# A change to a kernel

A Trainium2 kernel in raw Bass. Each change is traced through the code before it is run; then its result is given, and at the end why.

## The inputs

From the reference program:

~~~python
kernel_name = 'mk_metaformer_d1_conv_nchw1024_568e23'
~~~

The reference program's inputs, by name, type and shape:

~~~text
x: float32 [16, 1024, 12, 16]
L0_conv_cheb: float32 [3, 1024, 1024]
L0_conv_W1: float32 [12]
L0_conv_W2: float32 [16, 12]
L0_conv_W3: float32 [16]
L0_conv_bs: float32 [1, 1024, 1024]
L0_conv_Vs: float32 [1024, 1024]
L0_conv_U1: float32 [1024]
L0_conv_U2: float32 [16, 1024]
L0_conv_U3: float32 [16]
L0_conv_be: float32 [1, 12, 12]
L0_conv_Ve: float32 [12, 12]
L0_conv_Theta: float32 [3, 16, 16]
L0_ffn_W_base: float32 [1024, 1024]
L0_ffn_b_base: float32 [1024]
L0_ffn_gate_W: float32 [10, 1024]
L0_ffn_gate_b: float32 [10]
L0_ffn_lora_down: float32 [10, 4, 1024]
L0_ffn_lora_up: float32 [10, 1024, 4]
~~~

## The kernel

This version passes the check below. Parts that the changes do not touch are left out, as marked.

~~~python
import concourse.bass as bass
from concourse import mybir
from contextlib import ExitStack
B, N, T, F, K = 16, 1024, 12, 16, 3
P = 128
NT = N // P
C = T * F
HC = C // 2
HT = T // 2
KC = K * C
EXP, RANK = 10, 4
GC = EXP + EXP * RANK
# ... lines 13 to 16 left out
X_UP, K_UP = 256.0, 256.0
Y_UP = 32.0
V_UP, SIG_UP = 4096.0, 16384.0
CH_UP = 8192.0
W_UP, Z_UP = 4096.0, 256.0
def metaformer_program(nc, a, out):
    f32, f16, i32, u32 = mybir.dt.float32, mybir.dt.float16, mybir.dt.int32, mybir.dt.uint32
    ALU, ACT, AX = mybir.AluOpType, mybir.ActivationFunctionType, mybir.AxisListType
    ABSMAX = bass.bass_isa.ReduceOp.absmax
    def wait(eng, sem, value):
        if not (isinstance(value, int) and value <= 0):
            eng.wait_ge(sem, value)
    y_d = nc.dram_tensor("y_scratch", (B, P, NT, 2, KC), f16).ap()
    lr_d = nc.dram_tensor("lr_scratch", (B, 48, 2, N), f16).ap()
    x2_d = nc.dram_tensor("x2_scratch", (B, N, C), f32).ap()
# ... lines 32 to 35 left out
    with root:
        def make(stack):
            def sb(name, shape, dt=f32):
                return stack.enter_context(nc.sbuf_tensor(name, shape, dt))
            def ps(name, shape, dt=f32):
                return stack.enter_context(nc.psum_tensor(name, shape, dt))
# ... lines 42 to 53 stand in the diff
            for _ in range(3):
                link(nc.vector.scalar_tensor_tensor(half, guess, -0.5, guess, ALU.mult, ALU.mult))
                link(nc.vector.tensor_tensor(half, half, v, ALU.mult))
                link(nc.vector.scalar_tensor_tensor(guess, half, 1.5, guess, ALU.add, ALU.mult))
        NEWTON = 12
# ... lines 59 to 61 left out
        p2 = rsb("p2", [P, 8])
        rp2 = rsb("rp2", [P, 8])
        fac = rsb("fac", [P, 8])
        s_rootc = rsem("s_rootc")
        THETA, W1, W2, W3, VS, CHEB, WB, GD = range(8)
        mid = ExitStack()
        with mid:
            msb, mps, msem = make(mid)
            cheb = msb("cheb", [P, K, NT, N])
            vt = msb("vt_split", [P, 2, NT, N], f16)
            with ExitStack() as st:
                sb, ps, sem = make(st)
                amax = sb("amax", [P, 8])
                am_all = sb("am_all", [P, 8])
                vmax = sb("vmax", [P, NT])
# ... lines 77 to 85 left out
                thr = sb("thr", [HC, K, F])
                w2r = sb("w2r", [HC, 48])
                w3r = sb("w3r", [HC, 1])
                iw = sb("iw", [T, 16])
# ... lines 90 to 93 left out
                xr = sb("xr", [HC, 2, N])
                junk = sb("junk", [HC, N], f16)
                sm = sb("sm", [HC, 2, 2])
                sm2 = sb("sm2", [HC, 2])
                nmean = sb("nmean", [HC, 2])
# ... lines 99 to 103 left out
                rs = sb("rs", [HC, 2])
                nmr = sb("nmr", [HC, 2])
# ... lines 106 to 109 left out
                xt = sb("xt", [HC, 2, 2, 2, N], f16)
# ... lines 111 to 118 left out
                etr = sb("etr", [T, 2, HT, F])
                er = sb("er", [HC, 2, 16])
                kf = sb("kf", [HC, 2, K, T, F])
                kx = sb("kx", [HC, 2, 2, 2, KC], f16)
                klf = sb("klf", [HC, 2, P])
                kl = sb("kl", [HC, 2, 2, 2, P], f16)
                mh = sb("mh", [112, 512], f16)
                lrt = sb("lrt", [112, N], f16)
                yt = sb("yt", [P, 2, 2, KC], f16)
                p_y = ps("p_y", [P, 2, 2, 512])
                p_t = ps("p_t", [P, 2, 512])
                p_s = ps("p_s", [P, 512])
                p_e = ps("p_e", [P, 512])
# ... lines 132 to 143 left out
                with nc.Block() as block:
                    @block.sync
                    def _(sp):
                        sp.dma_start(xf[:, 0], x_b[0]).then_inc(s_x[0], 16)
                        sp.dma_start(ua[:, :, :], a["ua"].rearrange("(t p) c -> p t c", p=P)).then_inc(s["c"], 16)
                        for dst, src in ((ident, "ident"), (lrm, "lrm"), (sel_t, "sel_t"), (sel_u3, "sel_u3"), (sel_f, "sel_f"),
                                         (thr, "thr"), (w2r, "w2r"), (w3r, "w3r"), (iw, "iw"), (be, "be"), (vet, "vet")):
                            d = dst[:, :, :] if len(dst.shape) == 3 else dst[:, :]
                            sp.dma_start(d, a[src]).then_inc(s["c"], 16)
                        sp.dma_start(xf[:, 1], x_b[1]).then_inc(s_x[1], 16)
                        def step(i, par, p, load):
                            if load:
                                sp.wait_ge(s["tr"], 4 * i)
                                sp.dma_start(xf[:, 1 - par], x_b[i + 1]).then_inc(s_x[1 - par], 16)
                            if p is not None:
                                sp.wait_ge(s["lrl"], 2 * p + 2)
                                for g in range(2):
                                    sp.dma_start(lr_d[p, :, g], lrt[64 * g:64 * g + 48, :]).then_inc(s["lrst"], 16)
                                for t in range(NT):
                                    sp.wait_ge(s["yl"], 8 * p + t + 1)
                                    sp.dma_start(y_d[p, :, t], yt[:, t % 2, :, :]).then_inc(s_yst[t % 2], 16)
                        step(1, 1, 0, True)
                        with sp.Fori(1, B // 2 - 1) as d:
                            step(2 * d, 0, 2 * d - 1, True)
                            step(2 * d + 1, 1, 2 * d, True)
                        step(B - 2, 0, B - 3, True)
                        step(B - 1, 1, B - 2, False)
                        step(None, 0, B - 1, False)
                        sp.wait_ge(s["lrst"], 32 * B)
                        for h in range(2):
                            sp.wait_ge(s_yst[h], 16 * B * NT // 2)
                    @block.gpsimd
                    def _(pool):
                        nc.gpsimd.memset(ones[:, :], 1.0 / N).then_inc(s_rootc, 1)
                        nc.gpsimd.memset(amax[:, :], 0.0).then_inc(s_rootc, 1)
# ... lines 179 to 199 stand in the diff
                            x_low(2 * d + 1, 1)
                            pool.wait_ge(s["wmax"], d)
                            pool.dma_start(wstage[:, :], a["wt"].rearrange("(t p) o -> t p o", p=P)[d + 1]).then_inc(s["w"], 16)
                        x_low(B - 2, 0)
# ... lines 204 to 207 left out
                        nc.gpsimd.partition_all_reduce(am_all[:, CHEB:8], amax[:, CHEB:8], P, ABSMAX).then_inc(s["allC"], 1)
                    @block.vector
                    def _(dve):
                        def linker(sem_):
                            count = [0]
                            def link(ins):
                                count[0] += 1
                                ins.then_inc(sem_, 1)
                                dve.wait_ge(sem_, count[0])
                            return link
                        def powers(link, lo, hi):
                            link(nc.vector.tensor_scalar(am_all[:, lo:hi], am_all[:, lo:hi], 1e-30, None, ALU.max))
                            link(nc.vector.tensor_scalar(p2[:, lo:hi].bitcast(u32), am_all[:, lo:hi].bitcast(u32), 0x7F800000,
                                                         None, ALU.bitwise_and))
                            link(nc.vector.reciprocal(rp2[:, lo:hi], p2[:, lo:hi]))
                        dve.wait_ge(s["c"], 16 * 12)
                        dve.wait_ge(s_rootc, 5)
                        nc.vector.tensor_reduce(amax[0:HC, THETA:THETA + 1], thr[:, :, :], AX.XY, ALU.max,
                                                apply_absolute_value=True).then_inc(s["aA"], 1)
                        nc.vector.tensor_copy(amax[0:T, W1:W1 + 1], iw[:, 12:13]).then_inc(s["aA"], 1)
                        nc.vector.tensor_reduce(amax[0:HC, W2:W2 + 1], w2r[:, :], AX.X, ALU.max,
                                                apply_absolute_value=True).then_inc(s["aA"], 1)
                        nc.vector.tensor_copy(amax[0:HC, W3:W3 + 1], w3r[:, :]).then_inc(s["aA"], 1)
                        dve.wait_ge(s["uas"], 1)
                        nc.vector.tensor_scalar(uas[:, :], p_s[0:HC, 0:18], float(N), None, ALU.mult).then_inc(s["uasc"], 1)
                        dve.wait_ge(s["allA"], 1)
                        link = linker(s["pA"])
# ... lines 235 to 242 left out
                        def lr_low(p, h):
                            if p is None:
                                return
                            dve.wait_ge(s["lrh"], 2 * p + h + 1)
                            wait(dve, s["lrst"], 32 * p)
                            nc.vector.scalar_tensor_tensor(lrt[:, 512 * h:512 * h + 512], p_t[0:112, h, :], 1.0 / (X_UP * K_UP),
                                                           mh[:, :], ALU.mult, ALU.subtract).then_inc(s["lrl"], 1)
                        def y_low(p, t):
                            if p is None:
                                return
                            dve.wait_ge(s["yh"], 8 * p + t + 1)
                            nc.vector.scalar_tensor_tensor(
                                yt[:, t % 2, 1, :].rearrange("p (h c) -> p h c", h=2), p_y[:, t % 2, :, 0:KC // 2],
                                Y_UP / (X_UP * K_UP), yt[:, t % 2, 0, :].rearrange("p (h c) -> p h c", h=2),
                                ALU.mult, ALU.subtract).then_inc(s["yl"], 1)
                        def tables(part, d):
                            if part == 1:
                                dve.wait_ge(s["cheb"], 16 * K)
                                nc.vector.tensor_reduce(chmax[:, bass.ts(d, 1)], cheb[:, :, :, :].rearrange("p k t j -> p (k t j)")
                                                        [:, bass.ts(d, K * NT * N // 8)], AX.X, ALU.max,
                                                        apply_absolute_value=True).then_inc(s["chmax"], 1)
                            else:
# ... lines 265 to 296 stand in the diff
                                                    ALU.mult).then_inc(s["qs"], 1)
# ... lines 298 to 374 stand in the diff
                        dve.wait_ge(s["chmax"], 8)
                        nc.vector.tensor_reduce(amax[:, CHEB:CHEB + 1], chmax[:, :], AX.X, ALU.max).then_inc(s["aC"], 1)
                        dve.wait_ge(s["wmax"], 8)
                        nc.vector.tensor_reduce(amax[:, WB:WB + 1], wmax[:, :], AX.X, ALU.max).then_inc(s["aC"], 1)
                        dve.wait_ge(s["allC"], 1)
                        link = linker(s["pC"])
                        powers(link, CHEB, 8)
                        link(nc.vector.tensor_scalar(fac[:, 2:3], rp2[:, CHEB:CHEB + 1], CH_UP, None, ALU.mult))
                        link(nc.vector.scalar_tensor_tensor(fac[:, 3:4], p2[:, CHEB:CHEB + 1], 1.0 / (CH_UP * Y_UP),
                                                            p2[:, THETA:THETA + 1], ALU.mult, ALU.mult))
                    @block.scalar
                    def _(act):
                        def lr_high(p, h):
                            if p is None:
                                return
                            act.wait_ge(s["lr"], 2 * p + h + 1)
                            wait(act, s["lrl"], 2 * p + h)
                            nc.scalar.activation(mh[:, :], p_t[0:112, h, :], ACT.Copy, scale=lrm[0:112, 0:1]).then_inc(s["lrh"], 1)
                        def y_high(p, t):
                            if p is None:
                                return
                            act.wait_ge(s["y"], 8 * p + t + 1)
                            wait(act, s_yst[t % 2], 64 * p + 16 * (t // 2))
# ... lines 398 to 451 stand in the diff
                    def _(pe):
                        def lr(p, pp, h):
                            n = 0
                            for half in range(2):
                                for w, m in ((0, 0), (0, 1), (1, 0)):
                                    last = nc.tensor.matmul(p_t[:, h, :], kl[:, pp, w, half, :], xt[:, pp, m, half, 512 * h:512 * h + 512],
                                                            start=(n == 0), stop=(n == 5))
                                    n += 1
                            last.then_inc(s["lr"], 1)
                        def y(p, pp, t):
                            if p is None:
                                return
                            wait(pe, s["yl"], 8 * p + t - 1)
                            n = 0
                            for half in range(2):
                                for w, m in ((0, 0), (0, 1), (1, 0)):
                                    for c in range(2):
                                        last = nc.tensor.matmul(p_y[:, t % 2, c, 0:KC // 2], xt[:, pp, w, half, t * P:(t + 1) * P],
                                                                kx[:, pp, m, half, c * (KC // 2):(c + 1) * (KC // 2)],
                                                                start=(n == 0), stop=(n == 5))
                                    n += 1
                            last.then_inc(s["y"], 1)
                        def transposes(i, par, r):
                            if r >= 2:
                                pe.wait_ge(s["cp"], 4 * i + r - 1)
                            h, q = r // 2, r % 2
                            for t in range(4):
# ... lines 479 to 484 stand in the diff
                                if isinstance(i, int):
                                    pe.wait_ge(s_x[par], 16 * (i // 2) + 16)
                                else:
                                    pe.wait_ge(s_x[par], 16 * d + 16)
                                if p is not None:
# ... lines 490 to 495 stand in the diff
                                        last = nc.tensor.matmul(p_s[0:HC, 64 * h:64 * h + 18], xf[:, par, t, h * HC:(h + 1) * HC], ua[:, t, :],
                                                                start=(t == 0), stop=(t == NT - 1))
                                last.then_inc(s["q"], 1)
                                transposes(i, par, 2)
                                transposes(i, par, 3)
                            if p is not None:
                                pe.wait_ge(s["kll"], p + 1)
                                pe.wait_ge(s["xtl"], p + 1)
                                if i is not None:
                                    pe.wait_ge(s["cp"], 4 * i + 3)
                                lr(p, pp, 0)
                                if i is not None:
# ... lines 508 to 515 stand in the diff
                                for h in range(2):
                                    nc.tensor.matmul(p_e[0:F, 0:T], qs[:, h, 0:F], sel_u3[:, h, :], start=(h == 0), stop=(h == 1))
# ... lines 518 to 540 stand in the diff
                        for t in range(NT):
                            last = nc.tensor.matmul(p_s[0:HC, 0:18], ones[:, 0:HC], ua[:, t, :], start=(t == 0), stop=(t == NT - 1))
                        last.then_inc(s["uas"], 1)
# ... lines 544 to 546 left out
            with ExitStack() as st:
                sb, ps, sem = make(st)
                bst = sb("bs_tile", [P, 2, NT, P])
                lr = sb("lr", [P, 2, N], f16)
                z = sb("z", [P, NT, P])
                sig = sb("sig", [P, 2, 2, NT, P], f16)
                et2 = sb("e_t", [P, N])
# ... lines 554 to 602 left out
                with nc.Block() as block:
                    @block.sync
                    def _(sp):
                        def load_lr(b):
                            sp.dma_start(lr[0:48, :, :], lr_d[b]).then_inc(s_lr, 16)
                        def load_bs(j):
                            sp.dma_start(bst[:, j % 2], a["bs"][j % NT]).then_inc(s_bs[j % 2], 16)
                        def store(b, j):
                            wait(sp, s_x2, 8 * b + j + 1)
                            sp.dma_start(x2_b[b, :, j], x2t[:, j % 2]).then_inc(s_st[j % 2], 16)
                        def begin():
                            sp.wait_ge(s_lrpad, 1)
# ... lines 615 to 617 left out
                        def slot(b, j, first, last):
# ... lines 619 to 621 left out
                            if more:
                                wait(sp, s_z, 16 * b + 2 * j + 2)
# ... lines 624 to 821 left out
        with ExitStack() as st:
# ... lines 823 to 879 left out
            with nc.Block() as block:
# ... lines 881 to 939 left out
                        def link(ins):
                            links[0] += 1
                            ins.then_inc(s["f"], 1)
                            dve.wait_ge(s["f"], links[0])
# ... lines 944 to 1028 left out
                def _(act):
                    def prepare():
                        act.wait_ge(s["f"], 1)
                        act.wait_ge(s["c"], 16 * 5)
                        nc.scalar.activation(gx[:, 0], gst[:, :, :], ACT.Copy, scale=fc[:, 1:2]).then_inc(s["gh"], 1)
                    def w_high(lo, hi):
                        for t in range(lo, hi):
                            act.wait_ge(s_w[t // 4], 16)
                            nc.scalar.activation(wx[:, 0, t], wst[:, t], ACT.Copy, scale=fc[:, 0:1]).then_inc(s["wh"], 1)
                    def step(g, par, pg):
                        peeled = isinstance(g, int) and g == 0
                        def evac(t):
                            wait(act, s["o"], 8 * pg + t + 1)
                            wait(act, s_out[t % 4], 32 * pg + 16 * (t // 4))
                            nc.scalar.activation(ob[:, t % 4, :], p_o[:, t % 4, 0:TOK], ACT.Copy, scale=fc[:, 2:3]).then_inc(s["oev"], 1)
                        def z_high(h):
# ... lines 1045 to 1048 left out
                            nc.scalar.activation(zx[:, par, 0, 4 * h:4 * h + 4], zc[:, 4 * h:4 * h + 4], ACT.Copy, scale=Z_UP).then_inc(s["zh"], 1)
# ... lines 1050 to 1055 left out
                        if g is not None:
                            act.wait_ge(s["xc"], g + 1)
                            wait(act, s["sqs"], g)
                            nc.scalar.activation(sq3[:, :, :], zc[:, :, :], ACT.Square).then_inc(s["sq"], 1)
# ... lines 1060 to 1075 left out
                def _(pe):
                    def step(g, par, pg):
                        def gate():
                            pe.wait_ge(s["zl"], 2 * pg + 2)
                            for q in range(TG):
                                for c in range(NT):
                                    for w, m in ((0, 0), (0, 1), (1, 0)):
                                        last = nc.tensor.matmul(p_g[0:HC, q, 0:GC], zx[:, 1 - par, w, c, q * HC:(q + 1) * HC], gx[:, m, c],
                                                                start=(c == 0 and w == 0 and m == 0), stop=(c == NT - 1 and w == 1))
                            last.then_inc(s["gate"], 1)
                        def base(t):
                            wait(pe, s["oev"], 8 * pg + t - 3)
                            for c in range(NT):
                                for w, m in ((0, 0), (0, 1), (1, 0)):
                                    nc.tensor.matmul(p_o[:, t % 4, 0:TOK], wx[:, w, c, t * P:(t + 1) * P], zx[:, 1 - par, m, c],
                                                     start=(c == 0 and w == 0 and m == 0), stop=False)
                        def lora(t):
                            nc.tensor.matmul(p_o[:, t % 4, 0:TOK], upt[:, t * P:(t + 1) * P], hwt[:, :], start=False,
                                             stop=True).then_inc(s["o"], 1)
                        if pg is not None:
                            if isinstance(pg, int) and pg == 0:
                                pe.wait_ge(s["gl"], 1)
                            gate()
                            if isinstance(pg, int) and pg == 0:
                                pe.wait_ge(s["upl"], 1)
                                pe.wait_ge(s["wl"], NT)
                            base(0)
                        if g is not None:
                            pe.wait_ge(s["sum"], g + 1)
                            nc.tensor.matmul(p_m[:, 0:TOK], ones[:, :], sums3[:, :], start=True, stop=True).then_inc(s["mean"], 1)
                        if pg is not None:
                            base(1)
                            pe.wait_ge(s["hw"], pg + 1)
                            wait(pe, s["hwt"], pg)
                            for q in range(TG):
                                last = nc.tensor.transpose(p_h[:, q * HC:(q + 1) * HC], hw[:, q, :], ident[0:HC, 0:HC])
                            last.then_inc(s["hwtr"], 1)
                            base(2)
# ... lines 1114 to 1125 stand in the diff
                    pairs(pe, step, lambda: None)
def kernel(**inputs):
    import numpy as np
    import concourse.bacc as _bacc
# ... lines 1130 to 1134 left out
    sel_u3 = np.zeros((T, F, T), f4)
    for t in range(T):
        sel_u3[t, :, t] = g["U3"]
    lay = {
        "x": g["x"],
        "cheb": g["cheb"].reshape(K, NT, P, N).transpose(2, 0, 1, 3),
        "bs": g["bs"][0].reshape(NT, P, NT, P).transpose(2, 1, 0, 3),
        "vst": g["Vs"].T,
        "ua": np.concatenate([g["U2"].T, g["U1"][:, None], np.zeros((N, 1), f4)], 1),
# ... lines 1144 to 1146 left out
        "thr": np.tile(g["Theta"].transpose(1, 0, 2), (HT, 1, 1)),
        "w2r": np.tile(W2t, (HT, 4)),
        "w3r": np.tile(g["W3"][:, None], (HT, 1)),
# ... lines 1150 to 1172 left out
~~~

## The check

Each version is built for the chip and then run in the instruction-level simulator with its race detector on. The run must end, and the outputs must be finite and agree with the reference within bounds. A version can fail by a data race, a semaphore race, a deadlock, NaN or inf, wrong values, a read of memory that it has not written, or a refusal by the build. The simulator fills memory that was never written with NaN and refuses most reads of bytes that still belong to an earlier tile. The race detector takes semaphore waits and drains, with what follows from them, as order. Queue order serves between TensorE's matmuls and transposes, except in the row-tile case below; on another engine it does not order a compute instruction's write after an earlier compute instruction's read, whatever the distance. It also counts as data races, when nothing orders them, two engines on one PSUM bank and 32-partition quadrant, reads included; two matmuls from different row tiles of one tiling mode into one bank and quadrant; and two Pool instructions in which different Q7 cores both read or both write the same 16 partitions, the cores being counted from each operand's start partition. A wait on an engine's compute instruction covers its earlier compute instructions. Most reads of SBUF or PSUM bytes last written under another tensor's name are refused, padding included.

## Change 1, to the kernel above

~~~diff
--- before.py
+++ after.py
@@ -42,12 +42,15 @@
             def sem(name):
                 return stack.enter_context(nc.semaphore(name))
             return sb, ps, sem
-        def newton_rsqrt(dve, var, scale, v, bits, guess, half, chain, base, eps):
-            k = [base]
+        def newton_rsqrt(dve, var, scale, v, bits, guess, half, chain, base, eps, between=()):
+            k, n = [base], [0]
             def link(ins):
-                k[0] = k[0] + 1
+                k[0], n[0] = k[0] + 1, n[0] + 1
                 ins.then_inc(chain, 1)
                 dve.wait_ge(chain, k[0])
+                for after, work in between:
+                    if after == n[0]:
+                        work()
             link(nc.vector.tensor_scalar(v, var, scale, eps, ALU.mult, ALU.add))
             link(nc.vector.tensor_scalar(bits.bitcast(u32), v.bitcast(u32), 1, None, ALU.logical_shift_right))
             link(nc.vector.tensor_scalar(guess.bitcast(i32), bits.bitcast(i32), -1.0, 1597463007.0, ALU.mult, ALU.add))
@@ -179,21 +182,21 @@
                         nc.gpsimd.memset(klf[:, :, :], 0.0).then_inc(s_rootc, 1)
                         nc.gpsimd.memset(rg[:, :], 0.0).then_inc(s_rootc, 1)
                         nc.gpsimd.memset(sgt[:, :], 0.0).then_inc(s_rootc, 1)
-                        pool.dma_start(cheb[:, 1], a["vst"].rearrange("(t p) n -> p t n", p=P)).then_inc(s["vs"], 16)
                         pool.wait_ge(s["aA"], 4)
                         nc.gpsimd.partition_all_reduce(am_all[:, 0:4], amax[:, 0:4], P, ABSMAX).then_inc(s["allA"], 1)
+                        pool.dma_start(cheb[:, 1], a["vst"].rearrange("(t p) n -> p t n", p=P)).then_inc(s["vs"], 16)
                         for k in (0, 2):
                             pool.dma_start(cheb[:, k], a["cheb"][:, k]).then_inc(s["cheb"], 16)
                         pool.dma_start(gstage[:, :, :], a["gt"].rearrange("(t p) e -> p t e", p=P)).then_inc(s["gd"], 16)
-                        pool.wait_ge(s["aB"], 1)
-                        nc.gpsimd.partition_all_reduce(am_all[:, VS:VS + 1], amax[:, VS:VS + 1], P, ABSMAX).then_inc(s["allB"], 1)
                         pool.dma_start(wstage[:, :], a["wt"][P:2 * P, :]).then_inc(s["w"], 16)
                         def x_low(i, par):
                             pool.wait_ge(s["xth"], i + 1)
                             nc.gpsimd.tensor_tensor(xt[:, par, 1], xr[:, :, :], xt[:, par, 0], ALU.subtract).then_inc(s["xtl"], 1)
                         x_low(0, 0)
+                        pool.wait_ge(s["aB"], 1)
+                        nc.gpsimd.partition_all_reduce(am_all[:, VS:VS + 1], amax[:, VS:VS + 1], P, ABSMAX).then_inc(s["allB"], 1)
                         x_low(1, 1)
-                        pool.wait_ge(s["vl"], 1)
+                        pool.wait_ge(s["vl"], NT)
                         pool.dma_start(cheb[:, 1], a["cheb"][:, 1]).then_inc(s["cheb"], 16)
                         with pool.Fori(1, B // 2 - 1) as d:
                             x_low(2 * d, 0)
@@ -265,32 +268,79 @@
                                 dve.wait_ge(s["w"], 16 * NT if isinstance(d, int) else 16 * d)
                                 nc.vector.tensor_reduce(wmax[:, bass.ts(d, 1)], wstage[:, :], AX.X, ALU.max,
                                                         apply_absolute_value=True).then_inc(s["wmax"], 1)
+                        def vs_max(lo, hi):
+                            for t in range(lo, hi):
+                                if t == 0:
+                                    dve.wait_ge(s["vs"], 16)
+                                nc.vector.tensor_reduce(vmax[:, t:t + 1], cheb[:, 1, t, :], AX.X, ALU.max,
+                                                        apply_absolute_value=True).then_inc(s["vmax"], 1)
+                        def vs_scale():
+                            dve.wait_ge(s["vmax"], NT)
+                            nc.vector.tensor_reduce(amax[:, VS:VS + 1], vmax[:, :], AX.X, ALU.max).then_inc(s["aB"], 1)
+                            dve.wait_ge(s["allB"], 1)
+                            link = linker(s["pB"])
+                            powers(link, VS, VS + 1)
+                            link(nc.vector.tensor_scalar(fac[:, 1:2], p2[:, VS:VS + 1], 1.0 / (V_UP * SIG_UP), None, ALU.mult))
+                            link(nc.vector.tensor_scalar(fac[:, 4:5], rp2[:, VS:VS + 1], V_UP, None, ALU.mult))
+                        def v_low(t):
+                            dve.wait_ge(s["vh"], t + 1)
+                            nc.vector.scalar_tensor_tensor(vt[:, 1, t, :], cheb[:, 1, t, :], fac[:, 4:5], vt[:, 0, t, :],
+                                                           ALU.mult, ALU.subtract).then_inc(s["vl"], 1)
+                        def factors(p, pp):
+                            dve.wait_ge(s["erep"], p + 1)
+                            nc.vector.tensor_copy(er[:, :, :], p_e[0:HC, 64:96].rearrange("p (h u) -> p h u", h=2)).then_inc(s["er"], 1)
+                            dve.wait_ge(s["er"], p + 1)
+                            wait(dve, s["klh"], p)
+                            wait(dve, s["kll"], p)
+                            for h in range(2):
+                                nc.vector.tensor_scalar(klf[:, h, 0:48], w2r[:, :], er[:, h, 12:13], None, ALU.mult).then_inc(s["klf"], 1)
+                            nc.vector.tensor_scalar(klf[:, :, 64:112].rearrange("p h (g u) -> p h g u", g=4),
+                                                    er[:, :, 0:12].unsqueeze(2).broadcast_to([HC, 2, 4, T]),
+                                                    w3r[:, 0:1], None, ALU.mult).then_inc(s["klf"], 1)
+                            wait(dve, s["kh"], p)
+                            wait(dve, s["kl"], p)
+                            for h in range(2):
+                                nc.vector.tensor_tensor(kf[:, h], er[:, h, 0:12].unsqueeze(1).unsqueeze(3).broadcast_to([HC, K, T, F]),
+                                                        thr[:, :, :].unsqueeze(2).broadcast_to([HC, K, T, F]), ALU.mult).then_inc(s["kf"], 1)
+                            dve.wait_ge(s["klh"], p + 1)
+                            nc.vector.scalar_tensor_tensor(kl[:, pp, 1], klf[:, :, :], K_UP, kl[:, pp, 0], ALU.mult,
+                                                           ALU.subtract).then_inc(s["kll"], 1)
+                            dve.wait_ge(s["kh"], p + 1)
+                            nc.vector.scalar_tensor_tensor(kx[:, pp, 1], kf[:, :, :, :, :].rearrange("p h k u o -> p h (k u o)"), K_UP,
+                                                           kx[:, pp, 0], ALU.mult, ALU.subtract).then_inc(s["kl"], 1)
                         def step(i, par, p, d):
-                            if i is not None:
-                                dve.wait_ge(s["cp"], 4 * i + 4)
-                                nc.vector.tensor_reduce(sm2[:, :], sm[:, :, :], AX.X, ALU.add).then_inc(s["sm2"], 1)
-                                dve.wait_ge(s["sm2"], i + 1)
-                                wait(dve, s["sq"], 2 * i)
-                                nc.vector.tensor_scalar(nmean[:, :], sm2[:, :], -1.0 / N, None, ALU.mult).then_inc(s["nmean"], 1)
+                            first = isinstance(i, int) and i == 0
+                            second = isinstance(i, int) and i == 1
+                            if p is not None:
+                                factors(p, 1 - par)
                             if i is None:
                                 lr_low(p, 0)
                                 y_low(p, 0)
                                 lr_low(p, 1)
-                                for t in range(1, NT):
+                                y_low(p, 1)
+                                tables(1, 0)
+                                y_low(p, 2)
+                                y_low(p, 3)
+                                tables(0, 0)
+                                for t in range(4, NT):
                                     y_low(p, t)
-                                tables(0, 0)
-                                tables(1, 0)
                                 return
+                            dve.wait_ge(s["cp"], 4 * i + 4)
+                            nc.vector.tensor_reduce(sm2[:, :], sm[:, :, :], AX.X, ALU.add).then_inc(s["sm2"], 1)
+                            dve.wait_ge(s["sm2"], i + 1)
+                            wait(dve, s["sq"], 2 * i)
+                            nc.vector.tensor_scalar(nmean[:, :], sm2[:, :], -1.0 / N, None, ALU.mult).then_inc(s["nmean"], 1)
+                            y_low(p, 0)
                             dve.wait_ge(s["sq"], 2 * i + 2)
                             newton_rsqrt(dve, ss[:, :], 1.0 / N, nv[:, :], nb[:, :], ng[:, :], nh[:, :], s["newt"],
-                                         NEWTON * i, 1e-6)
+                                         NEWTON * i, 1e-6, ((3, lambda: y_low(p, 1)), (9, lambda: y_low(p, 2))))
                             nc.vector.tensor_scalar(rs[:, :], ng[:, :], X_UP, None, ALU.mult).then_inc(s["rs"], 1)
-                            dve.wait_ge(s["rs"], i + 1)
-                            nc.vector.tensor_tensor(nmr[:, :], nmean[:, :], rs[:, :], ALU.mult).then_inc(s["nmr"], 1)
                             dve.wait_ge(s["q"], i + 1)
                             for h in range(2):
                                 nc.vector.scalar_tensor_tensor(qt[:, h, :], uas[:, :], nmean[:, h:h + 1], p_s[0:HC, 64 * h:64 * h + 18],
                                                                ALU.mult, ALU.add).then_inc(s["qt"], 1)
+                            dve.wait_ge(s["rs"], i + 1)
+                            nc.vector.tensor_tensor(nmr[:, :], nmean[:, :], rs[:, :], ALU.mult).then_inc(s["nmr"], 1)
                             dve.wait_ge(s["qt"], 2 * i + 2)
                             wait(dve, s["rg"], i)
                             nc.vector.tensor_tensor(qs[:, :, :], qt[:, :, :], ng[:, :].unsqueeze(2).broadcast_to([HC, 2, 18]),
@@ -298,77 +348,49 @@
                             dve.wait_ge(s["qs"], i + 1)
                             nc.vector.tensor_tensor(dg[:, :, :], sel_f[:, :].unsqueeze(1).broadcast_to([HC, 2, F]),
                                                     qs[:, :, 16:17].broadcast_to([HC, 2, F]), ALU.mult).then_inc(s["dg"], 1)
-                            lr_low(p, 0)
-                            y_low(p, 0)
-                            lr_low(p, 1)
-                            y_low(p, 1)
+                            y_low(p, 3)
+                            if first:
+                                vs_max(0, 4)
                             dve.wait_ge(s["rg"], i + 1)
                             wait(dve, s["prod"], i)
                             nc.vector.tensor_copy(rg[:, 0:32].rearrange("p (a t) -> p a t", a=2)[:, :, 0:T],
                                                   p_e[0:F, 0:32].rearrange("p (a t) -> p a t", a=2)[:, :, 0:T]).then_inc(s["rgs"], 1)
+                            lr_low(p, 0)
+                            y_low(p, 4)
                             dve.wait_ge(s["nmr"], i + 1)
                             for h in range(2):
                                 nc.vector.tensor_scalar(xr[:, h, :], xr[:, h, :], rs[:, h:h + 1], nmr[:, h:h + 1],
                                                         ALU.mult, ALU.add).then_inc(s["v"], 1)
-                            y_low(p, 2)
                             dve.wait_ge(s["prod"], i + 1)
                             wait(dve, s["tanh"], i)
                             nc.vector.tensor_tensor(zt[:, :], p_e[0:T, 32:32 + T], be[:, :], ALU.add).then_inc(s["zt"], 1)
+                            lr_low(p, 1)
+                            y_low(p, 5)
+                            if first:
+                                vs_max(4, NT)
                             dve.wait_ge(s["tanh"], i + 1)
                             wait(dve, s["el"], i)
                             nc.vector.tensor_scalar(sgt[:, 0:T], tht[:, :], 0.5, 0.5, ALU.mult, ALU.add).then_inc(s["sg"], 1)
-                            y_low(p, 3)
+                            y_low(p, 6)
                             dve.wait_ge(s["el"], i + 1)
                             wait(dve, s["eex"], i)
                             nc.vector.tensor_reduce(emx[:, :], p_e[0:T, 48:48 + T], AX.X, ALU.max, negate=True).then_inc(s["emx"], 1)
-                            y_low(p, 4)
+                            if first:
+                                vs_scale()
+                            elif not second:
+                                tables(par, d)
                             dve.wait_ge(s["eex"], i + 1)
                             nc.vector.reciprocal(erc[:, :], esm[:, :]).then_inc(s["erc"], 1)
+                            y_low(p, 7)
                             dve.wait_ge(s["erc"], i + 1)
                             nc.vector.tensor_scalar(et[:, :], eex[:, :], erc[:, 0:1], None, ALU.mult).then_inc(s["et"], 1)
                             dve.wait_ge(s["et"], i + 1)
                             wait(dve, s["erep"], i)
                             nc.vector.tensor_copy(etr[:, :, :, :].rearrange("p h t f -> p (h t) f"),
                                                   et[:, :].unsqueeze(2).broadcast_to([T, T, F])).then_inc(s["etr"], 1)
-                            y_low(p, 5)
-                            dve.wait_ge(s["erep"], i + 1)
-                            nc.vector.tensor_copy(er[:, :, :], p_e[0:HC, 64:96].rearrange("p (h u) -> p h u", h=2)).then_inc(s["er"], 1)
-                            dve.wait_ge(s["er"], i + 1)
-                            wait(dve, s["klh"], i)
-                            wait(dve, s["kll"], i)
-                            for h in range(2):
-                                nc.vector.tensor_scalar(klf[:, h, 0:48], w2r[:, :], er[:, h, 12:13], None, ALU.mult).then_inc(s["klf"], 1)
-                            nc.vector.tensor_scalar(klf[:, :, 64:112].rearrange("p h (g u) -> p h g u", g=4),
-                                                    er[:, :, 0:12].unsqueeze(2).broadcast_to([HC, 2, 4, T]),
-                                                    w3r[:, 0:1], None, ALU.mult).then_inc(s["klf"], 1)
-                            wait(dve, s["kh"], i)
-                            wait(dve, s["kl"], i)
-                            for h in range(2):
-                                nc.vector.tensor_tensor(kf[:, h], er[:, h, 0:12].unsqueeze(1).unsqueeze(3).broadcast_to([HC, K, T, F]),
-                                                        thr[:, :, :].unsqueeze(2).broadcast_to([HC, K, T, F]), ALU.mult).then_inc(s["kf"], 1)
-                            dve.wait_ge(s["klh"], i + 1)
-                            nc.vector.scalar_tensor_tensor(kl[:, par, 1], klf[:, :, :], K_UP, kl[:, par, 0], ALU.mult,
-                                                           ALU.subtract).then_inc(s["kll"], 1)
-                            y_low(p, 6)
-                            dve.wait_ge(s["kh"], i + 1)
-                            nc.vector.scalar_tensor_tensor(kx[:, par, 1], kf[:, :, :, :, :].rearrange("p h k u o -> p h (k u o)"), K_UP,
-                                                           kx[:, par, 0], ALU.mult, ALU.subtract).then_inc(s["kl"], 1)
-                            y_low(p, 7)
-                            if isinstance(i, int) and i == 0:
-                                dve.wait_ge(s["vs"], 16)
-                                nc.vector.tensor_reduce(amax[:, VS:VS + 1], cheb[:, 1], AX.XY, ALU.max,
-                                                        apply_absolute_value=True).then_inc(s["aB"], 1)
-                                dve.wait_ge(s["allB"], 1)
-                                link = linker(s["pB"])
-                                powers(link, VS, VS + 1)
-                                link(nc.vector.tensor_scalar(fac[:, 1:2], p2[:, VS:VS + 1], 1.0 / (V_UP * SIG_UP), None, ALU.mult))
-                                link(nc.vector.tensor_scalar(fac[:, 4:5], rp2[:, VS:VS + 1], V_UP, None, ALU.mult))
-                            elif isinstance(i, int):
-                                dve.wait_ge(s["vh"], 1)
-                                nc.vector.scalar_tensor_tensor(vt[:, 1], cheb[:, 1], fac[:, 4:5], vt[:, 0],
-                                                               ALU.mult, ALU.subtract).then_inc(s["vl"], 1)
-                            else:
-                                tables(par, d)
+                            if second:
+                                for t in range(NT):
+                                    v_low(t)
                         batch_steps(dve, step)
                         dve.wait_ge(s["gd"], 16)
                         nc.vector.tensor_reduce(amax[:, GD:GD + 1], gstage[:, :, :], AX.XY, ALU.max, apply_absolute_value=True).then_inc(s["aC"], 1)
@@ -398,54 +420,61 @@
                             nc.scalar.activation(yt[:, t % 2, 0, :].rearrange("p (h c) -> p h c", h=2),
                                                  p_y[:, t % 2, :, 0:KC // 2], ACT.Copy,
                                                  scale=Y_UP / (X_UP * K_UP)).then_inc(s["yh"], 1)
+                        def x_copy(i, r):
+                            act.wait_ge(s["tr"], 4 * i + r + 1)
+                            h, q = r // 2, r % 2
+                            nc.scalar.activation(xr[:, h, 512 * q:512 * q + 512], p_t[0:HC, q, :], ACT.Copy,
+                                                 accum_out=sm[:, h, q:q + 1]).then_inc(s["cp"], 1)
+                        def factors(p, pp):
+                            act.wait_ge(s["klf"], 3 * p + 3)
+                            nc.scalar.activation(kl[:, pp, 0], klf[:, :, :], ACT.Copy, scale=K_UP).then_inc(s["klh"], 1)
+                            act.wait_ge(s["kf"], 2 * p + 2)
+                            nc.scalar.activation(kx[:, pp, 0], kf[:, :, :, :, :].rearrange("p h k u o -> p h (k u o)"), ACT.Copy,
+                                                 scale=K_UP).then_inc(s["kh"], 1)
                         def step(i, par, p, d):
-                            if i is not None:
-                                wait(act, s["xtl"], i)
-                                for r in range(4):
-                                    act.wait_ge(s["tr"], 4 * i + r + 1)
-                                    h, q = r // 2, r % 2
-                                    nc.scalar.activation(xr[:, h, 512 * q:512 * q + 512], p_t[0:HC, q, :], ACT.Copy,
-                                                         accum_out=sm[:, h, q:q + 1]).then_inc(s["cp"], 1)
                             if i is None:
+                                factors(p, 1 - par)
                                 lr_high(p, 0)
                                 y_high(p, 0)
                                 lr_high(p, 1)
                                 for t in range(1, NT):
                                     y_high(p, t)
                                 return
+                            wait(act, s["xtl"], i)
+                            x_copy(i, 0)
+                            x_copy(i, 1)
+                            if p is not None:
+                                factors(p, 1 - par)
+                            x_copy(i, 2)
+                            x_copy(i, 3)
                             act.wait_ge(s["nmean"], i + 1)
                             for h in range(2):
                                 wait(act, s["sq"], 2 * i + h)
                                 nc.scalar.activation(junk[:, :], xr[:, h, :], ACT.Square, bias=nmean[:, h:h + 1],
                                                      accum_out=ss[:, h:h + 1]).then_inc(s["sq"], 1)
+                                y_high(p, h)
+                            y_high(p, 2)
                             lr_high(p, 0)
-                            y_high(p, 0)
+                            y_high(p, 3)
                             lr_high(p, 1)
-                            y_high(p, 1)
-                            y_high(p, 2)
+                            y_high(p, 4)
                             act.wait_ge(s["zt"], i + 1)
                             wait(act, s["sg"], i)
                             nc.scalar.activation(tht[:, :], zt[:, :], ACT.Tanh, scale=0.5).then_inc(s["tanh"], 1)
-                            y_high(p, 3)
-                            act.wait_ge(s["v"], 2 * i + 2)
-                            wait(act, s["y"], 8 * (i - 1))
-                            nc.scalar.activation(xt[:, par, 0], xr[:, :, :], ACT.Copy).then_inc(s["xth"], 1)
+                            y_high(p, 5)
+                            y_high(p, 6)
                             act.wait_ge(s["emx"], i + 1)
                             wait(act, s["et"], i)
                             nc.scalar.activation(eex[:, :], p_e[0:T, 48:48 + T], ACT.Exp, bias=emx[:, 0:1],
                                                  accum_out=esm[:, :]).then_inc(s["eex"], 1)
-                            y_high(p, 4)
-                            y_high(p, 5)
-                            act.wait_ge(s["klf"], 3 * i + 3)
-                            nc.scalar.activation(kl[:, par, 0], klf[:, :, :], ACT.Copy, scale=K_UP).then_inc(s["klh"], 1)
-                            act.wait_ge(s["kf"], 2 * i + 2)
-                            nc.scalar.activation(kx[:, par, 0], kf[:, :, :, :, :].rearrange("p h k u o -> p h (k u o)"), ACT.Copy,
-                                                 scale=K_UP).then_inc(s["kh"], 1)
-                            y_high(p, 6)
                             y_high(p, 7)
+                            act.wait_ge(s["v"], 2 * i + 2)
+                            wait(act, s["y"], 8 * (i - 1))
+                            nc.scalar.activation(xt[:, par, 0], xr[:, :, :], ACT.Copy).then_inc(s["xth"], 1)
                             if isinstance(i, int) and i == 1:
                                 act.wait_ge(s["pB"], 5)
-                                nc.scalar.activation(vt[:, 0], cheb[:, 1], ACT.Copy, scale=fac[:, 4:5]).then_inc(s["vh"], 1)
+                                for t in range(NT):
+                                    nc.scalar.activation(vt[:, 0, t, :], cheb[:, 1, t, :], ACT.Copy, scale=fac[:, 4:5]).then_inc(s["vh"], 1)
                         act.wait_ge(s["pA"], 10)
                         batch_steps(act, step)
                     @block.tensor
@@ -479,6 +508,12 @@
                                 last = nc.tensor.transpose(p_t[0:HC, q, t * P:(t + 1) * P],
                                                            xf[:, par, 4 * q + t, h * HC:(h + 1) * HC], ident[:, :])
                             last.then_inc(s["tr"], 1)
+                        def replicate(p):
+                            pe.wait_ge(s["etr"], p + 1)
+                            for h in range(2):
+                                last = nc.tensor.matmul(p_e[0:HC, 64 + 16 * h:64 + 16 * h + 16],
+                                                        etr[:, h].rearrange("p t f -> p (t f)"), iw[:, :], start=True, stop=True)
+                            last.then_inc(s["erep"], 1)
                         def step(i, par, p, d):
                             pp = 1 - par
                             if i is not None:
@@ -490,6 +525,9 @@
                                     wait(pe, s["lrl"], 2 * p)
                                 transposes(i, par, 0)
                                 transposes(i, par, 1)
+                            if p is not None:
+                                replicate(p)
+                            if i is not None:
                                 wait(pe, s["qt"], 2 * i)
                                 for h in range(2):
                                     for t in range(NT):
@@ -508,8 +546,8 @@
                                     pe.wait_ge(s["cp"], 4 * i + 4)
                                 lr(p, pp, 1)
                                 pe.wait_ge(s["kl"], p + 1)
-                            y(p, pp, 0)
-                            y(p, pp, 1)
+                            for t in range(5):
+                                y(p, pp, t)
                             if i is not None:
                                 pe.wait_ge(s["dg"], i + 1)
                                 wait(pe, s["er"], i)
@@ -518,23 +556,14 @@
                                 for h in range(2):
                                     last = nc.tensor.matmul(p_e[0:F, 16:16 + T], dg[:, h, :], sel_t[:, h, :], start=(h == 0), stop=(h == 1))
                                 last.then_inc(s["rg"], 1)
-                            y(p, pp, 2)
+                            y(p, pp, 5)
                             if i is not None:
                                 pe.wait_ge(s["rgs"], i + 1)
                                 nc.tensor.matmul(p_e[0:64, 32:32 + T], rg[:, 16:80], rg[:, 0:T], start=True, stop=True).then_inc(s["prod"], 1)
-                            y(p, pp, 3)
+                            y(p, pp, 6)
                             if i is not None:
                                 pe.wait_ge(s["sg"], i + 1)
                                 nc.tensor.matmul(p_e[0:64, 48:48 + T], sgt[:, :], vet[:, :], start=True, stop=True).then_inc(s["el"], 1)
-                            y(p, pp, 4)
-                            y(p, pp, 5)
-                            if i is not None:
-                                pe.wait_ge(s["etr"], i + 1)
-                                for h in range(2):
-                                    last = nc.tensor.matmul(p_e[0:HC, 64 + 16 * h:64 + 16 * h + 16],
-                                                            etr[:, h].rearrange("p t f -> p (t f)"), iw[:, :], start=True, stop=True)
-                                last.then_inc(s["erep"], 1)
-                            y(p, pp, 6)
                             y(p, pp, 7)
                         pe.wait_ge(s_rootc, 5)
                         pe.wait_ge(s["c"], 16 * 12)
@@ -1114,12 +1143,14 @@
                             pe.wait_ge(s["hwt"], pg + 1)
                             for t in range(3):
                                 lora(t)
+                            base(3)
                         if g is not None:
                             pe.wait_ge(s["sqs"], g + 1)
                             pe.wait_ge(s["xc"], g + 1)
                             nc.tensor.matmul(p_m[:, 0:TOK], ones[:, :], sqs3[:, :], start=True, stop=True).then_inc(s["var"], 1)
                         if pg is not None:
-                            for t in range(3, NT):
+                            lora(3)
+                            for t in range(4, NT):
                                 base(t)
                                 lora(t)
                     pe.wait_ge(s["init"], 3)
~~~

### Trace

1. The diff in order.
   - `newton_rsqrt` gains `between`, called after a given link.
   - Pool: the `vst` load moves behind allA, the VS reduce moves behind `x_low(0, 0)`, and the reload of `cheb[:, 1]` waits for vl at NT.
   - Vector: new `vs_max`, `vs_scale`, `v_low(t)` and `factors(p, pp)` (er, klf, kf, kl, kx moved into the next step). `y_low`, `lr_low` and `tables` are re-placed.
   - Scalar: new `x_copy` and `factors`, with `y_high` and `lr_high` re-placed.
   - TensorE: `replicate(p)` moves into the next step, `y` 0..4 run before the rg matmuls, and 5, 6, 7 follow singly.
   - Last phase: `base(3)` comes before the variance matmul.
   - The sync block is untouched.

2. Pool and the start. In step 0 Vector runs `vs_max(0, 4)`, `vs_max(4, NT)` and then `vs_scale()`, which waits allB. Pool reaches that reduce after `x_low(0, 0)`, which waits xth >= 1. Does Scalar reach xth without Vector passing allB? The xt copy waits v >= 2 and follows the exp, which waits emx >= 1. Vector issues both before `vs_scale()`. No cycle. The 8 increments of vmax match `wait_ge(s["vmax"], NT)`, and `vmax` is [P, 8] and wholly written before its reduce. The declaration of the vmax semaphore lies in left-out lines.

3. `cheb[:, 1]` reload. Pool waits vl >= 8; the last `v_low(7)` waits vh >= 8. All eight reads on each engine therefore precede the overwrite. The vs_max reads sit earlier on Vector, and a wait on an engine's compute instruction covers its earlier compute instructions.

4. `replicate(0)` in step 1. It waits etr >= 1 and writes `p_e[0:96, 64:96]`. Earlier p_e readers of step 0 are the exp (before et, before etr) and Vector's emx, both ordered. The next rg matmul waits er >= i. With i = 1, er reaches 1 in `factors(0)` on Vector, so the p_e copy is over before TensorE writes the bank again. Closed.

5. Factors in step 1. Vector writes klf (3 increments) and kf (2). Scalar waits klf >= 3 and kf >= 2, issues klh and kh, and Vector follows with kll and kl. Scalar reaches its `factors` after `x_copy(1, 0)` and `x_copy(1, 1)`, which need tr 5 and 6. TensorE gives those before `replicate(0)`. Then `x_copy` 2 and 3 need transposes 2 and 3, which wait cp >= 5 and 6, already given. cp reaches 8, nmean follows, and lr(0, ·) runs after kll >= 1, xtl >= 1 and cp 7 and 8. No block so far.

6. TensorE y in step 1, p = 0. `y(p, pp, t)` waits yl >= t - 1: t = 0, 1 pass; t = 2 needs yl 1, t = 3 needs 2, t = 4 needs 3. Vector supplies `y_low` 0 after nmean, 1 after link 3 and 2 after link 9. These need yh 1, 2, 3.

7. Can Scalar supply yh 3? Its order in step 1 is now: Square h = 0, `y_high(p, 0)`, Square h = 1, `y_high(p, 1)`, `y_high(p, 2)`, `lr_high(p, 0)`, `y_high(p, 3)`, `lr_high(p, 1)`. `y_high` waits `wait(act, s_yst[t % 2], 64 * p + 16 * (t // 2))`.
   - p = 0, t = 0 and t = 1: value 0, skipped.
   - p = 0, t = 2: s_yst[0] >= 16.

8. Who raises s_yst[0] to 16? Only sync's `sp.dma_start(y_d[p, :, t], yt[:, t % 2, :, :]).then_inc(s_yst[t % 2], 16)`, for t = 0 of p = 0. In front of it in the same queue stands `sp.wait_ge(s["lrl"], 2 * p + 2)`, that is lrl >= 2, ahead of the lr stores and of the t loop. So no y tile of batch 0 is stored before both `lr_low` calls of batch 0 have run.

9. Who raises lrl? `lr_low(0, 0)` waits lrh >= 1, and `lr_low(0, 1)` waits lrh >= 2. Each lrh increment comes from `lr_high`, which stands after `y_high(0, 2)` on Scalar. Both calls sit behind the instruction that waits for s_yst[0]. Scalar waits sync, sync waits Vector's lrl, and Vector's lrl waits Scalar's lrh.

10. Does an earlier increment spare it? In step 0 p is None, so neither `lr_high` nor `y_high` acts and s_yst is 0. Sync enters p = 0 with `step(1, 1, 0, True)`. Before the change, `lr_high` 0 and 1 both preceded `y_high` 2 on Scalar, and `lr_low` 0 and 1 preceded `y_low(p, 1)` on Vector, so lrl reached 2 before the first slot was reused. The two yt slots hold t = 0 and 1 only, and t = 2 is the first reuse, which is exactly the value that cannot arrive.

11. Vector's side agrees. It stops at `y_low(0, 2)` after link 9, waiting yh >= 3. TensorE stops at `y(0, pp, 4)`, waiting yl >= 3. Even a freely running Vector could not help, as lrh stays 0.

12. Remaining places, briefly. Moving nmr behind qt keeps its rs wait, and xr's update waits nmr. In the last phase `base(3)` waits oev >= 8*pg, which is the previous group's evacuations. It writes `p_o[:, 3]` with `start` on its own bank, and `lora(3)` closes it. Nothing fails there, and that phase is never reached.

13. Weighing. The new reads and copies up to batch 1 are ordered by printed waits. The Scalar, sync and Vector cycle at p = 0, t = 2 does not depend on timing: it needs an increment that follows itself. The forecast is that the run stops in step 1 with every engine waiting.

Verdict before the run: it deadlocks (chance of passing: 3 in 100).

### Result

The version deadlocked.

~~~text
DeadlockException: Deadlock detected!
simulate(): machine quiescent with 40 timeline(s) still parked — deadlock:
  core 0 I-1072: parked on SemWait { wait: SyncWait { sync_type: semaphore, id: 166, ant_name: Some("s1_ystore0"), wait_mode: sem_ge_imm, wait_value: Some(16), wait_reg: None }, receive_overhead_ns: 8 }
  core 0 I-1536: parked on SemWait { wait: SyncWait { sync_type: semaphore, id: 163, ant_name: Some("s1_yl"), wait_mode: sem_ge_imm, wait_value: Some(3), wait_reg: None }, receive_overhead_ns: 29 }
  core 0 I-361: parked on SemWait { wait: SyncWait { sync_type: semaphore, id: 155, ant_name: Some("s1_xth"), wait_mode: sem_ge_im
~~~

## Trying a fix

Steps 7 to 10 found it: `s1_ystore0` at 16 is Scalar's wait in `y_high(0, 2)`, and `s1_yl` at 3 is TensorE's in `y(0, pp, 4)`; the third entry is cut. A repair must free the y stores from both `lrl` increments; swapping `lr_high` alone leaves Vector's order blocking.

~~~diff
--- before.py
+++ after.py
@@ -160,10 +160,10 @@
                                 sp.dma_start(xf[:, 1 - par], x_b[i + 1]).then_inc(s_x[1 - par], 16)
                             if p is not None:
+                                for t in range(NT):
+                                    sp.wait_ge(s["yl"], 8 * p + t + 1)
+                                    sp.dma_start(y_d[p, :, t], yt[:, t % 2, :, :]).then_inc(s_yst[t % 2], 16)
                                 sp.wait_ge(s["lrl"], 2 * p + 2)
                                 for g in range(2):
                                     sp.dma_start(lr_d[p, :, g], lrt[64 * g:64 * g + 48, :]).then_inc(s["lrst"], 16)
-                                for t in range(NT):
-                                    sp.wait_ge(s["yl"], 8 * p + t + 1)
-                                    sp.dma_start(y_d[p, :, t], yt[:, t % 2, :, :]).then_inc(s_yst[t % 2], 16)
                         step(1, 1, 0, True)
                         with sp.Fori(1, B // 2 - 1) as d:
~~~

Each y store now needs only `yl`, so slot 0 is stored before `y_high(p, 2)` reuses it. The `lr` stores keep their `lrl` wait, and `lrst` still guards `lrt` until the next batch's `lr_low`, which follows `y_low(p, 7)`; no cycle arises there. Totals of `lrst` and `s_yst` are unchanged. The remaining risk is a fault hidden in the reordered steps or the last phase, whose evacuation order is left out; the printed waits look closed. Chance of passing: 86 in 100.

The patched version passed the check.

The run confirms that moving the `lrl` wait and both `lr_d` stores behind the tile loop breaks the cycle; it was not run on a chip. This cures the fault and keeps the whole change, which had not touched the sync block. It gives up issuing the `lr_d` stores before tiles 5 to 7; by the printed waits, directly after tile 4 would also serve. "Each y store now needs only `yl`" is too strong: `tr` and the previous batch's `lrl` wait stand ahead in the queue. "A repair must free the y stores from both `lrl` increments" is too strong as well: moving the `lr_high` and `lr_low` calls back ahead of the first slot reuse on both queues, as before the change, would also break this cycle, but it would take back a part of the change.

## Why change 1 failed

The rule comes from the code's own waits: a queue that frees ring slots must not wait, ahead of the freeing store, for work that follows the reuse of the slot. In the sync block the `lrl` wait stood before all stores of `yt`.

Before the change this was harmless. Scalar ran both `lr_high` calls ahead of `y_high(p, 2)`, and Vector ran both `lr_low` calls ahead of `y_low(p, 1)`.

A chip would hang too: the waits are in the program, and the Trainium skill's page on debugging hangs names unsatisfiable semaphore waits as a cause. Not run there.

The trace in hindsight. Steps 7 to 9 decided it and hold, and the `yl` >= 3 that steps 6 and 11 gave for TensorE agrees with the run. Step 10's comparison holds for the order on both Scalar and Vector. Step 4's list of the step 0 readers of `p_e` is incomplete: Vector's copy into `rg` and its add into `zt` read it too. Both stand before `etr` on Vector, so its conclusion holds. Step 12's "on its own bank" rests on the left-out declaration of `p_o`. The result settles the deadlock; the patched version keeps the other moved work and passed, which shows no second fault behind the first in this check.

To carry over. When a producer's order on one queue is changed, read the store queue that frees its ring slots, even if it is unchanged: check that no store that frees a slot waits, even through an unrelated wait ahead of it, on work now placed behind the reuse of that slot.
